# A change to a kernel

A Trainium2 kernel in Tile. Each change is traced through the code before it is run; then its result is given, and at the end why.

## The inputs

From the reference program:

~~~python
kernel_name = 'mk_decoder_postln_d1_seqx_r2_1d0daa'
~~~

The reference program's inputs, by name, type and shape:

~~~text
x: float32 [8, 224, 512]
ctx_768: float32 [8, 750, 384]
L0_attn_norm_w: float32 [512]
L0_attn_Wq: float32 [512, 1024]
L0_attn_Wkv: float32 [512, 2048]
L0_attn_Wo: float32 [1024, 512]
L0_attn_q_gamma: float32 [16, 64]
L0_attn_k_gamma: float32 [16, 64]
L0_xattn_Wq: float32 [512, 1024]
L0_xattn_Wk: float32 [384, 1024]
L0_xattn_Wv: float32 [384, 1024]
L0_xattn_Wo: float32 [1024, 512]
L0_xattn_bo: float32 [512]
L0_ffn_w_gate: float32 [2048, 512]
L0_ffn_w_up: float32 [2048, 512]
L0_ffn_w_down: float32 [512, 2048]
~~~

## The kernel

This version passes the check below. Parts that the changes do not touch are left out, as marked.

~~~python
from contextlib import ExitStack
import concourse.bass as bass
import concourse.tile as tile
from concourse import mybir
from concourse._compat import with_exitstack
from concourse.masks import make_identity
F32 = mybir.dt.float32
BF16 = mybir.dt.bfloat16
AF = mybir.ActivationFunctionType
ALU = mybir.AluOpType
AX = mybir.AxisListType
PSUM = bass.MemoryType.PSUM
ENGINES = {
    mybir.EngineType.PE,
    mybir.EngineType.DVE,
    mybir.EngineType.Activation,
    mybir.EngineType.Pool,
}
B, S, DIM = 8, 224, 512
SC, CD = 750, 384
HEADS, DH = 16, 64
INNER = HEADS * DH
HID = 2048
P = 128
Q32 = 32
KEYS = ((0, P), (P, S - P))
NT = len(KEYS)
NX = B * S // P
KD = DIM // P
KC = CD // P
NPAIR = HEADS // 2
CT = 125
NCT = SC // CT
HALF = SC // 2
QH = 4
NCHUNK = 4
CHUNK = DIM * HID // P // NCHUNK
PIECE = 1024
SOFTCLAMP = 50.0
SCALE = DH**-0.5
RMS_EPS = 1.1920928955078125e-07
LN_EPS = 1e-5
CLIP = 1e-5
ROUND = 12582912.0
@with_exitstack
def decoder_block(ctx: ExitStack, tc: tile.TileContext, a: dict, out: bass.AP):
    nc = tc.nc
    const = ctx.enter_context(tc.tile_pool(name="const", bufs=1))
    resid = ctx.enter_context(tc.tile_pool(name="resid", bufs=1))
    wpool = ctx.enter_context(tc.tile_pool(name="weights", bufs=4))
    stat = ctx.enter_context(tc.tile_pool(name="stat", bufs=4))
    x = [resid.tile([P, DIM], F32, name=f"x{i}") for i in range(NX)]
    x_in = a["x"].rearrange("b s d -> (b s) d")
    x_out = out.rearrange("b s d -> (b s) d")
    def load_x(i):
        nc.sync.dma_start(out=x[i], in_=x_in[i * P : (i + 1) * P, :])
    def load_w(name, k, n, part=0):
        w = wpool.tile([P, k, n], F32, tag="w", name=name)
        src = a[name][:, part * n : (part + 1) * n].rearrange("(k p) n -> p k n", p=P)
        for c in range(0, n, 512):
            nc.sync.dma_start(out=w[:, :, c : c + 512], in_=src[:, :, c : c + 512])
        return w
    ws = [wpool.tile([P, KD, INNER], F32, tag="w", name=n) for n in ("wq", "wk", "wv")]
    def load_cols(j, c0, c1):
        name, at = (("attn_Wq", 0), ("attn_Wkv", 0), ("attn_Wkv", INNER))[j]
        src = a[name].rearrange("(k p) n -> p k n", p=P)
        nc.sync.dma_start(out=ws[j][:, :, c0:c1], in_=src[:, :, at + c0 : at + c1])
    norm_w = const.tile([P, KD, 1], F32, name="norm_w")
    nc.sync.dma_start(out=norm_w[:, :, 0], in_=a["norm_w"])
    load_x(0)
    load_cols(0, 0, P)
# ... lines 72 to 74 left out
    gam = const.tile([P, 2, NPAIR, 1], F32, name="gam")
    nc.sync.dma_start(out=gam[:, 0, :, 0], in_=a["q_gamma"])
    nc.sync.dma_start(out=gam[:, 1, :, 0], in_=a["k_gamma"])
    load_cols(2, 0, 512)
    for cols in ((P, 2 * P), (2 * P, INNER)):
        for j in range(2):
            load_cols(j, *cols)
    for i in range(4, NX // 2):
        load_x(i)
    load_cols(2, 512, INNER)
    wq, wk, wv = ws
    for i in range(NX // 2, NX):
        load_x(i)
    wo = load_w("attn_Wo", INNER // P, DIM)
    ident = const.tile([P, P], F32, name="ident")
    make_identity(nc, ident)
    ident16 = const.tile([P, P], BF16, name="ident16")
    nc.vector.tensor_copy(ident16, ident)
    mhalf = const.tile([P, 1], F32, name="mhalf")
    nc.gpsimd.memset(mhalf, -0.5)
    ones = const.tile([P, P], F32, name="ones")
    nc.gpsimd.memset(ones, 1.0)
    gscale = const.tile([P, 2, NPAIR, 1], F32, name="gscale")
    def rsqrt(y, v):
        nc.gpsimd.tensor_tensor(
            y, v, mhalf.to_broadcast([P, v.shape[-1]]), ALU.pow
        )
    def statistics(y, mv, ve):
        st = stat.tile([P, 6], F32, name="ln_st")
        nc.vector.bn_stats(st, y)
        nc.vector.bn_aggr(mv, st)
        nc.vector.tensor_scalar(ve, mv[:, 1:2], LN_EPS, None, ALU.add)
    def layernorm(tiles):
        n = len(tiles)
        mv = stat.tile([P, n, 2], F32, tag=f"ln_mv{n}", name="ln_mv")
        ve = stat.tile([P, n, 1], F32, tag=f"ln_ve{n}", name="ln_ve")
        rs = stat.tile([P, n, 1], F32, tag=f"ln_rs{n}", name="ln_rs")
        for j, i in enumerate(tiles):
            statistics(x[i], mv[:, j, :], ve[:, j, :])
        rsqrt(rs[:, :, 0], ve[:, :, 0])
        def scale():
            for j, i in enumerate(tiles):
                nc.vector.tensor_scalar(
                    x[i], x[i], mv[:, j, 0:1], rs[:, j, :], ALU.subtract, ALU.mult
                )
        return scale
    def pieces(i):
        at = i * P
        while at < (i + 1) * P:
            b = at // S
            n = min((i + 1) * P, (b + 1) * S) - at
            yield b, at - b * S, at - i * P, n
            at += n
# ... lines 128 to 130 left out
    completes = [range(S * b // P, S * (b + 1) // P) for b in range(B)]
    def key_pieces(i):
        for b, c, at, n in pieces(i):
            while n:
                kt = c // P
                row = c % P
                m = min([n, P - row] + [64 if s == 64 else 32 for s in (row, at) if s])
                yield b, kt, row, at, m
                c, at, n = c + m, at + m, n - m
    def project_out(ps, oT, w, i, name, pairs=(0, NPAIR), mm=None):
        if pairs[0] == 0:
            mm = ps.tile([P, DIM], F32, tag="mm", name=name)
# ... lines 143 to 155 left out
    G = 2 * S
    NG = B // 2
    NS = NG * NPAIR
    NB = S // Q32
    TAIL = G % P
# ... lines 161 to 163 left out
    with tc.tile_pool(name="a_sb", bufs=2) as sb, tc.tile_pool(
        name="a_mm", bufs=3, space=PSUM
    ) as ps_mm, tc.tile_pool(name="a_sc", bufs=2, space=PSUM) as ps_sc, tc.tile_pool(
        name="a_ov", bufs=1, space=PSUM
    ) as ps_ov, tc.manual_schedule(engines=ENGINES):
        xnT = sb.tile([P, KD, 2 * G], F32, name="xnT", bufs=1)
        rms = stat.tile([P, NX], F32, name="rms", bufs=1)
        rms_rs = stat.tile([P, NX], F32, name="rms_rs", bufs=1)
        trs, mms = {}, {}
        xn, qk, sq_qk, inv, v, oT, rcs = {}, {}, {}, {}, {}, {}, {}
        prs = [sb.tile([P, 2, NT, S], F32, name=f"pr{i}", bufs=1) for i in range(2)]
        for pr in prs:
            nc.gpsimd.memset(pr[KEYS[1][1] :, :, 1], 0.0)
        def square(i):
            sq = sb.tile([P, DIM], F32, name="sq_x", bufs=1)
            nc.scalar.activation(sq, x[i], AF.Square, accum_out=rms[:, i : i + 1])
        def rms_norms(i0, i1):
            r = rms[:, i0:i1]
            nc.vector.tensor_scalar(r, r, 1.0 / DIM, RMS_EPS, ALU.mult, ALU.add)
            rsqrt(rms_rs[:, i0:i1], r)
        def scale_x(i, eng=None):
            xn[i] = sb.tile([P, DIM], F32, name="xn")
            rs = rms_rs[:, i : i + 1]
            if eng is None:
                nc.scalar.activation(xn[i], x[i], AF.Identity, scale=rs)
            else:
                eng.tensor_scalar(xn[i], x[i], rs, None, ALU.mult)
        def transpose_xn(i):
            y = xn.pop(i)
            trs[i] = tr = ps_mm.tile([P, KD, P], F32, tag="mm", name="tr_x")
            for k in range(KD):
                nc.tensor.transpose(tr[:, k, :], y[:, k * P : (k + 1) * P], ident)
        def copy_xn(i):
            c = i * P % (2 * G)
            nc.vector.tensor_tensor(
                xnT[:, :, c : c + P], trs.pop(i), norm_w.to_broadcast([P, KD, P]),
                ALU.mult,
            )
        def project_qk(m):
            for w in range(2):
                block_qk(m, w, (0, G))
        def block_qk(m, w, cols):
            g, hp = divmod(m, NPAIR)
            c0, c1 = cols
            if (w, c0) == (0, 0):
                qk[m] = sb.tile([P, 2, G], F32, name="qk", bufs=3)
                sq_qk[m] = sb.tile([P, 2, G], F32, name="sq_qk")
            if c0 == 0:
                mms[w] = ps_mm.tile([P, G], F32, tag="mm", name="mm_qk")
# ... lines 213 to 224 left out
        def head_norms(m):
            quarter = sb.tile([P, 4 * NB], F32, name="nm_q", bufs=1)
# ... lines 227 to 230 left out
            other = sb.tile([P, 4 * NB], F32, name="nm_o", bufs=1)
# ... lines 232 to 238 left out
            inv[m] = sb.tile([P, 2, 2 * NB, 1], F32, name="nm_i")
            rsqrt(inv[m].rearrange("p w b o -> p (w b o)"), quarter)
        def scale_qk(m):
            rb, r = sq_qk.pop(m), inv.pop(m)
            for w in range(2):
                nc.vector.transpose(rb[:, w], r[:, w].to_broadcast([P, 2 * NB, Q32]))
            for w in range(2):
                nc.vector.scalar_tensor_tensor(
                    qk[m][:, w], qk[m][:, w], gscale[:, w, m % NPAIR, :], rb[:, w],
                    ALU.mult, ALU.mult,
                )
        def project_v(i, c):
            mm = ps_mm.tile([P, 512], F32, tag="mm", name="mm_v")
# ... lines 252 to 260 left out
            for b, kt, row, at, n in key_pieces(i):
                if (b, c) not in v:
                    v[b, c] = sb.tile([P, NT, 512], F32, name="v", bufs=6)
                nc.scalar.copy(v[b, c][row : row + n, kt, :], mm[at : at + n, :])
        def self_scores(m):
            qT, kT = qk[m][:, 0], qk[m][:, 1]
            scs = []
            for u in range(2):
                sc = ps_sc.tile([P, 2, 512], F32, name="sc_a")
# ... lines 270 to 291 left out
        def inverse_sums(m):
            quarter = sb.tile([P, 2, 2, NB, NT, P // Q32], F32, name="sm_q", bufs=1)
# ... lines 294 to 305 left out
            tot = sb.tile([Q32, 2, 2, NB], F32, name="sm_t", bufs=1)
# ... lines 307 to 310 left out
            isum = sb.tile([P, 2, 2 * NB, 1], F32, name="sm_i", bufs=1)
# ... lines 312 to 320 left out
            rcs[m] = sb.tile([P, 2, S], F32, name="rc_a", bufs=1)
# ... lines 322 to 328 left out
        def self_values(m):
            g, hp = divmod(m, NPAIR)
            ov = ps_ov.tile([P, 2, 256], F32, name="ov_a")
            for u in range(2):
                vt, pr = v[2 * g + u, hp // 4], prs[u]
                for kt, (_, n) in enumerate(KEYS):
                    for j in range(2):
                        h0, c = j * DH, (2 * hp + j) % 8 * DH
                        nc.tensor.matmul(
                            ov[h0 : h0 + DH, u, :S],
                            lhsT=vt[:n, kt, c : c + DH],
                            rhs=pr[:n, j, kt, :],
                            start=(kt == 0),
                            stop=(kt == NT - 1),
                        )
            oT[m] = sb.tile([P, 2, S], F32, name="oT", bufs=14)
            nc.vector.tensor_tensor(oT[m], ov[:, :, :S], rcs.pop(m), ALU.mult)
            if g % 2 == 0:
                if hp == 0:
                    tails[g] = sb.tile([P, NPAIR, TAIL], F32, name="oT_tail", bufs=1)
                nc.gpsimd.tensor_copy(tails[g][:, hp, :], oT[m][:, 1, S - TAIL :])
        def self_output(g, i, hp0=0, hp1=NPAIR):
            if hp0 == 0:
                outs[i] = ps_mm.tile([P, DIM], F32, tag="mm", name="mm_o")
            mm = outs[i]
            at = i * P - g * G
            for hp in range(hp0, hp1):
                o = oT[g * NPAIR + hp].rearrange("p u q -> p (u q)")
                if at < 0:
                    parts = ((0, tails[g - 1][:, hp, :]), (TAIL, o[:, : P - TAIL]))
                else:
                    parts = ((0, o[:, at : at + P]),)
                for row, lhsT in parts:
                    nc.tensor.matmul(
                        mm[row : row + lhsT.shape[-1], :],
                        lhsT=lhsT,
                        rhs=wo[:, hp, :],
                        start=(hp == 0),
                        stop=(hp == NPAIR - 1),
                    )
            if hp1 < NPAIR:
                return
            nc.vector.tensor_tensor(x[i], mm, x[i], ALU.add)
            due.append(i)
        tails, outs, due, scales = {}, {}, [], []
        for i in range(4):
            square(i)
        rms_norms(0, 1)
# ... lines 377 to 392 left out
        block_qk(0, 1, (0, G))
        nc.vector.tensor_scalar(gscale, gam, 1.0, DH**0.5, ALU.add, ALU.mult)
        head_norms(0)
        project_v(0, 0)
# ... lines 397 to 403 left out
        for m in range(NS):
            g, hp = divmod(m, NPAIR)
            if m > 0:
                self_values(m - 1)
            self_scores(m)
            for i in due:
                scales.append(layernorm([i]))
            due.clear()
            if m + 1 < NS:
                scale_qk(m + 1)
            if m + 2 < NS:
                project_qk(m + 2)
            sums = inverse_sums(m)
            next(sums)
            if m + 2 < NS:
                head_norms(m + 2)
            c = 1 - hp // 4
            tiles = opened[g + hp // 4] if g + hp // 4 < NG else ()
            if hp % 4 < len(tiles):
                project_v(tiles[hp % 4], c)
            for _ in sums:
                pass
            for f in scales:
                f()
            scales.clear()
            ahead = opened[g + 1] if g + 1 < NG else ()
            if 2 <= hp < 2 + len(ahead):
                transpose_xn(ahead[hp - 2])
                copy_xn(ahead[hp - 2])
            if hp in out_at[g]:
                self_output(g - 1, closed[g - 1][out_at[g].index(hp)])
            if hp == 0:
                for i in ahead:
                    square(i)
                if ahead:
                    rms_norms(ahead[0], ahead[-1] + 1)
            if 1 <= hp < 1 + len(ahead):
                scale_x(ahead[hp - 1])
            if m == NS - 3:
                xwk = load_w("xattn_Wk", KC, INNER)
                xwq = load_w("xattn_Wq", KD, INNER)
                xwv = load_w("xattn_Wv", KC, INNER)
        last = closed[NG - 1]
        for i in last[:2]:
            self_output(NG - 1, i, 0, NPAIR - 1)
        self_values(NS - 1)
        for i in last[:2]:
            self_output(NG - 1, i, NPAIR - 1)
        for i in last[2:]:
            self_output(NG - 1, i)
        for i in due:
            layernorm([i])()
    wmean = const.tile([P, 3], F32, name="wmean")
    wscale = const.tile([P, 3], F32, name="wscale")
    parts = const.tile([P, 3, NCHUNK], F32, name="w_parts")
    dram = ctx.enter_context(tc.tile_pool(name="dram", bufs=1, space=bass.MemoryType.DRAM))
    ternary = [dram.tile([P, NCHUNK, CHUNK], BF16, name=f"tern{i}") for i in range(3)]
    wdeq = const.tile([P, 3], F32, name="wdeq")
    rounder = const.tile([P, 1], F32, name="rounder")
    nc.vector.memset(rounder, ROUND)
    unrounder = const.tile([P, 1], F32, name="unrounder")
    nc.vector.memset(unrounder, -ROUND)
    ln_mv = const.tile([P, NX, 2], F32, name="ln_mvs")
    ln_ve = const.tile([P, NX, 1], F32, name="ln_ves")
    ln_rs = const.tile([P, NX, 1], F32, name="ln_rss")
    x_mx = const.tile([P, NX, 1], F32, name="x_mx")
    x_qs = const.tile([P, NX, 1], F32, name="x_qs")
    x_deq = const.tile([P, NX, 2], F32, name="x_deq")
    quant = ctx.enter_context(tc.tile_pool(name="quant", bufs=1, reuse_waits="tile"))
    xqTs = {}
    def roots(i0, i1):
        rsqrt(ln_rs[:, i0:i1, 0], ln_ve[:, i0:i1, 0])
    def normalise_x(i):
        nc.vector.tensor_scalar(
            x[i], x[i], ln_mv[:, i, 0:1], ln_rs[:, i, :], ALU.subtract, ALU.mult
        )
        nc.vector.tensor_reduce(
            x_mx[:, i, :], x[i], AX.X, ALU.max, apply_absolute_value=True
        )
    def row_scale(qs, mx):
        nc.vector.tensor_scalar(mx, mx, CLIP, None, ALU.max)
        nc.vector.reciprocal(qs, mx)
        nc.vector.tensor_scalar(qs, qs, 127.0, None, ALU.mult)
    def row_scales(i0, i1):
        mx = x_mx[:, i0:i1, 0]
        row_scale(x_qs[:, i0:i1, 0], mx)
        for j in range(2):
            nc.vector.tensor_scalar(
                x_deq[:, i0:i1, j], mx, wdeq[:, j : j + 1], None, ALU.mult
            )
    def quantise_x(i):
        r = quant.tile([P, DIM], F32, name="xq_r")
        nc.scalar.activation(r, x[i], AF.Identity, bias=rounder, scale=x_qs[:, i, :])
        q = quant.tile([P, DIM], BF16, name="xq_q")
        nc.scalar.activation(q, r, AF.Identity, bias=unrounder)
        xqTs[i] = quant.tile([P, KD, P], BF16, name="xqT", bufs=3)
        nc.sync.dma_start_transpose(out=xqTs[i], in_=q)
    with tc.tile_pool(name="c_sb", bufs=2, reuse_waits="tile") as sb, tc.tile_pool(
        name="c_mm", bufs=7, space=PSUM, reuse_waits="tile"
    ) as ps_mm, tc.tile_pool(
        name="c_ov", bufs=1, space=PSUM, reuse_waits="tile"
    ) as ps_ov, tc.manual_schedule(engines=ENGINES):
        def load_context(b):
            cT = sb.tile([P, KC, SC], F32, name="cT", bufs=1)
            nc.sync.dma_start(
                out=cT, in_=a["ctxT"][b].rearrange("(k p) s -> p k s", p=P)
            )
            return cT
        cT = load_context(0)
        xwo = load_w("xattn_Wo", INNER // P, DIM)
        bo = sb.tile([P, DIM], F32, name="bo", bufs=1)
        nc.sync.dma_start(out=bo, in_=a["xattn_bo"].partition_broadcast(P))
        stage = sb.tile([P, 2, CHUNK], F32, name="w_stage", bufs=1)
        oT = sb.tile([P, NPAIR, 2 * S], F32, name="coT", bufs=1)
        mx = sb.tile([P, 2, S], F32, name="cmx", bufs=1)
        nc.vector.memset(mx, -3.0e38)
        csm = sb.tile([P, 2, S], F32, name="csm", bufs=1)
        nc.vector.memset(csm, 0.0)
        xT = {}
        def stage_chunk(i, c, s):
            name = ("w_gateT", "w_upT", "w_downT")[i]
            kk = (HID // P if i == 2 else KD) // NCHUNK
            nc.sync.dma_start(
                out=stage[:, s, :].rearrange("p (k n) -> p k n", k=kk),
                in_=a[name].rearrange("(k p) n -> p k n", p=P)[:, c * kk : (c + 1) * kk, :],
            )
        def weight_sum(i, c, s):
            nc.scalar.activation(
                stage[:, s, :], stage[:, s, :], AF.Abs, accum_out=parts[:, i, c : c + 1]
            )
        def weight_means():
            tot = ps_mm.tile([P, 3, NCHUNK], F32, tag="mm", name="w_tot")
            nc.tensor.matmul(
                tot.rearrange("p i c -> p (i c)"),
                lhsT=ones,
                rhs=parts.rearrange("p i c -> p (i c)"),
                start=True,
                stop=True,
            )
            nc.vector.tensor_reduce(wmean, tot, AX.X, ALU.add)
            nc.vector.tensor_scalar(
                wmean, wmean, 1.0 / (DIM * HID), CLIP, ALU.mult, ALU.max
            )
            nc.vector.reciprocal(wscale, wmean)
            nc.vector.tensor_scalar(wdeq, wmean, 1.0 / 127.0, None, ALU.mult)
        def weight_round(i, c, s, h):
            piece = stage[:, s, h * PIECE : (h + 1) * PIECE]
            nc.scalar.activation(
                piece, piece, AF.Identity, bias=rounder, scale=wscale[:, i : i + 1]
            )
            return lambda: nc.vector.tensor_scalar(
                piece, piece, ROUND - 1.0, ROUND + 1.0, ALU.max, ALU.min
            )
        def weight_store(i, c, s, h):
            piece = stage[:, s, h * PIECE : (h + 1) * PIECE]
            w = sb.tile([P, PIECE], BF16, name="w_t", bufs=1)
            nc.scalar.activation(w, piece, AF.Identity, bias=unrounder)
            nc.sync.dma_start(
                out=ternary[i][:, c, h * PIECE : (h + 1) * PIECE], in_=w
            )
        def load_ternary(i, k, n):
            w = wpool.tile([P, k, n], BF16, tag="w", name=f"ternary{i}")
            nc.sync.dma_start(
                out=w.rearrange("p k n -> p (k n)"),
                in_=ternary[i].rearrange("p c n -> p (c n)"),
            )
            return w
        def weight_steps():
            chunks = [(i, c) for i in range(3) for c in range(NCHUNK)]
            stage_chunk(*chunks[0], 0)
            for n, (i, c) in enumerate(chunks):
                yield
                if n + 1 < len(chunks):
                    stage_chunk(*chunks[n + 1], (n + 1) % 2)
                weight_sum(i, c, n % 2)
            yield
            stage_chunk(*chunks[0], 0)
            weight_means()
            before = None
            for n, (i, c) in enumerate(chunks):
                for h in range(CHUNK // PIECE):
                    yield
                    if before:
                        weight_store(*before)
                    if h == 0 and n + 1 < len(chunks):
                        stage_chunk(*chunks[n + 1], (n + 1) % 2)
                    before = (i, c, n % 2, h)
                    late.append(weight_round(*before))
            yield
            weight_store(*before)
        def transpose_x(b):
            for i in needs[b]:
                tr = ps_mm.tile([P, KD, P], F32, tag="mm", name="tr_x1")
                for k in range(KD):
                    nc.tensor.transpose(
                        tr[:, k, :], x[i][:, k * P : (k + 1) * P], ident
                    )
                for pb, c, at, n in pieces(i):
                    if pb not in xT:
                        xT[pb] = sb.tile([P, KD, S], F32, name="xT")
                    nc.scalar.copy(xT[pb][:, :, c : c + n], tr[:, :, at : at + n])
        VN = QH * DH
        def values(cT, g, v, half):
            for c0, n in ((3 * half, 2), (3 * half + 2, 1)):
                mm = ps_mm.tile([CT, 2, VN], F32, tag="mm", name="mm_v")
                for i in range(n):
                    c = c0 + i
                    for k in range(KC):
                        nc.tensor.matmul(
                            mm[:, i, :],
                            lhsT=cT[:, k, c * CT : (c + 1) * CT],
                            rhs=xwv[:, k, g * VN : (g + 1) * VN],
                            start=(k == 0),
                            stop=(k == KC - 1),
                        )
                nc.scalar.copy(v[:, c0 : c0 + n, :], mm[:, 0:n, :])
        def keys(cT, hp, kT, c):
            mm = ps_mm.tile([P, HALF], F32, tag="mm", name="mm_k")
            for k in range(KC):
                nc.tensor.matmul(
                    mm,
                    lhsT=xwk[:, k, hp * P : (hp + 1) * P],
                    rhs=cT[:, k, c * HALF : (c + 1) * HALF],
                    start=(k == 0),
                    stop=(k == KC - 1),
                )
            nc.scalar.copy(kT[:, c * HALF : (c + 1) * HALF], mm)
        def queries(xT, hp):
            qT = sb.tile([P, S], F32, name="cqT")
            mm = ps_mm.tile([P, S], F32, tag="mm", name="mm_q")
            for k in range(KD):
                nc.tensor.matmul(
                    mm,
                    lhsT=xwq[:, k, hp * P : (hp + 1) * P],
                    rhs=xT[:, k, :],
                    start=(k == 0),
                    stop=(k == KD - 1),
                )
            nc.vector.tensor_scalar(qT, mm, SCALE, None, ALU.mult)
            return qT
        def scores(kT, qT):
            pT = sb.tile([CT, 2, NCT, S], F32, name="cpT")
            m2 = sb.tile([CT, 2, 2, S], F32, name="cm2", bufs=1)
            for c2 in range(NCT // 2):
                sc = [
                    ps_mm.tile([CT, 2, S], F32, tag="mm", name=f"sc_c{j}")
                    for j in range(2)
                ]
                for i in range(2):
                    ct = 2 * c2 + i
                    for j in range(2):
                        h0 = j * DH
                        nc.tensor.matmul(
                            sc[j][:, i, :],
                            lhsT=kT[h0 : h0 + DH, ct * CT : (ct + 1) * CT],
                            rhs=qT[h0 : h0 + DH, :],
                            start=True,
                            stop=True,
                        )
                for j in range(2):
                    nc.scalar.copy(pT[:, j, 2 * c2 : 2 * c2 + 2, :], sc[j])
                    if c2 > 0:
                        nc.vector.tensor_tensor(
                            m2[:, j], sc[j], pT[:, j, 0:2, :] if c2 == 1 else m2[:, j],
                            ALU.max,
                        )
            nc.vector.tensor_tensor(
                mx[:CT], m2[:, :, 0, :], m2[:, :, 1, :], ALU.max
            )
            return pT
        def across(first, last):
            kinds = slice(1 if last else 0, 1 if first else 2)
            quarter = sb.tile([P, 2, 2 * NB], F32, name="mx_r", bufs=1)
            for k, y, op in ((0, mx, ALU.max), (1, csm, ALU.add))[kinds]:
                nc.vector.tensor_reduce(
                    quarter[:, k], y.rearrange("p j (b c) -> p (j b) c", c=Q32), AX.X, op,
                    apply_transpose=True,
                )
            side = sb.tile([Q32, 2, 2 * NB, P // Q32], F32, name="mx_s", bufs=1)
            for g in range(P // Q32):
                nc.vector.tensor_copy(
                    side[:, kinds, :, g], quarter[g * Q32 : (g + 1) * Q32, kinds]
                )
            res = sb.tile([P, 4, NB, 1], F32, name="mx_n")
            if not last:
                nc.vector.tensor_reduce(
                    res[:Q32, 1:3, :, 0].rearrange("p j b -> p (j b)"), side[:, 0], AX.X,
                    ALU.max, negate=True,
                )
            if not first:
                tot = sb.tile([Q32, 2, NB], F32, name="mx_t", bufs=1)
                nc.vector.tensor_reduce(
                    tot.rearrange("p j b -> p (j b)"), side[:, 1], AX.X, ALU.add
                )
                nc.vector.reciprocal(res[:Q32, 0:4:3, :, 0], tot)
            for g in range(1, P // Q32):
                lo, hi = (0, 3) if g == 1 else (1, 4)
                if first:
                    lo, hi = 1, 3
                elif last:
                    lo, hi = (0, 1) if g == 1 else (3, 4)
                own = slice(lo, hi)
                nc.vector.tensor_copy(
                    res[g * Q32 : (g + 1) * Q32, own, :, 0], res[:Q32, own, :, 0]
                )
            return res
        def negated_maxima(res):
            nm = ps_mm.tile([P, 2, S], F32, tag="mm", name="mx_b")
            nc.vector.transpose(
                nm.rearrange("p j q -> p (j q)"),
                res[:, 1:3].rearrange("p j b o -> p (j b) o").to_broadcast([P, 2 * NB, Q32]),
            )
            return nm
        def exponentials(pT, nm):
            psum = csm[:CT]
            for j in range(2):
                nc.vector.tensor_tensor(
                    pT[:, j],
                    pT[:, j],
                    nm[:CT, j]
                    .rearrange("p (o q) -> p o q", o=1)
                    .to_broadcast([CT, NCT, S]),
                    ALU.add,
                )
                nc.scalar.activation(pT[:, j], pT[:, j], AF.Exp)
                half = sb.tile([CT, NCT // 2, S], F32, name="csh", bufs=1)
                nc.gpsimd.tensor_tensor(half, pT[:, j, 0:3], pT[:, j, 3:6], ALU.add)
                nc.gpsimd.tensor_tensor(psum[:, j], half[:, 0], half[:, 1], ALU.add)
                nc.gpsimd.tensor_tensor(psum[:, j], psum[:, j], half[:, 2], ALU.add)
        def weighted(hp, pT, v):
            ov = ps_ov.tile([P, S], F32, name="ov_c")
            for ct in range(NCT):
                for j in range(2):
                    h0, hq = j * DH, (2 * hp + j) % QH
                    nc.tensor.matmul(
                        ov[h0 : h0 + DH, :],
                        lhsT=v[:, ct, hq * DH : (hq + 1) * DH],
                        rhs=pT[:, j, ct, :],
                        start=(ct == 0),
                        stop=(ct == NCT - 1),
                    )
            return ov
        def normalise(b, hp, ov, res):
            rc = sb.tile([P, S], F32, name="rc_c", bufs=1)
            for j in range(2):
                half = slice(j * DH, (j + 1) * DH)
                nc.vector.transpose(
                    rc[half], res[half, 3 * j].to_broadcast([DH, NB, Q32])
                )
            c = b % 2 * S
            nc.vector.tensor_tensor(oT[:, hp, c : c + S], ov, rc, ALU.mult)
        def cross_project(i, k0, k1):
            outs[i] = project_out(
                ps_mm, oT, xwo, i, "mm_co", (k0, k1), outs.get(i)
            )
        def cross_add(i):
            nc.gpsimd.tensor_tensor(x[i], x[i], bo, ALU.add)
            nc.vector.tensor_tensor(x[i], outs.pop(i), x[i], ALU.add)
            statistics(x[i], ln_mv[:, i, :], ln_ve[:, i, :])
        def cross_finish(i):
            cross_project(i, 0, NPAIR)
            cross_add(i)
        norm_at = {}
        for n, i0, i1 in ((4 * NPAIR + 2, 0, 7), (7 * NPAIR + 1, 7, NX - 3)):
            norm_at[n] = (roots, i0, i1)
            for i in range(i0, i1):
                norm_at[n + 1 + i - i0] = (normalise_x, i)
            norm_at[n + 1 + i1 - i0] = (row_scales, i0, i1)
        norm_at[6 * NPAIR] = (quantise_x, 0)
        norm_at[6 * NPAIR + 1] = (quantise_x, 1)
        units = [(b, hp) for b in range(B) for hp in range(NPAIR)]
        steps = weight_steps()
        kq, vs, outs = {}, {}, {}
        late = []
        def half_values(n):
            g = (n + 1) // 2
            if g < len(units) // 2:
                if (n + 1) % 2 == 0:
                    vs[g] = sb.tile([CT, NCT, VN], F32, name="cv")
                values(cT, g % (NPAIR // 2), vs[g], (n + 1) % 2)
        END_U = len(units) - 1
        for n in range(-1, len(units)):
            if n >= 0:
                b, hp = units[n]
                pT = scores(*kq.pop(n))
                res = across(n == 0, False)
                nm = negated_maxima(res)
                norm = norm_at.get(n)
                if norm is None or norm[0] is not roots:
                    next(steps, None)
            if n >= 1:
                ov = weighted(units[n - 1][1], got, vs[(n - 1) // 2])
            if n < END_U:
                nb, nhp = units[n + 1]
                if nhp == 0:
                    transpose_x(nb)
                kT = sb.tile([P, SC], F32, name="ckT")
                keys(cT, nhp, kT, 0)
            if n >= 0:
                exponentials(pT, nm)
                got = pT
            if n < END_U:
                keys(cT, nhp, kT, 1)
                kq[n + 1] = (kT, queries(xT[nb], nhp))
            if n >= 1:
                normalise(*units[n - 1], ov, res)
            if n < END_U:
                half_values(n)
                if nhp == NPAIR - 1 and nb + 1 < B:
                    cT = load_context(nb + 1)
            for f in late:
                f()
            late.clear()
            if n >= 0 and norm is not None:
                norm[0](*norm[1:])
            if n >= 1 and units[n - 1][1] == NPAIR - 1:
                for i in completes[units[n - 1][0]]:
                    if i != NX - 3:
                        cross_finish(i)
            if n == END_U - 1:
                wg = load_ternary(0, KD, HID)
                wu = load_ternary(1, KD, HID)
                wd = load_ternary(2, HID // P, DIM)
        cross_finish(NX - 3)
        cross_project(NX - 2, 0, NPAIR - 1)
        ov = weighted(units[END_U][1], got, vs[END_U // 2])
        normalise(*units[END_U], ov, across(False, True))
        cross_project(NX - 1, 0, NPAIR - 1)
        for i in (NX - 2, NX - 1):
            cross_project(i, NPAIR - 1, NPAIR)
            cross_add(i)
    with tc.tile_pool(name="f_sb", bufs=2, reuse_waits="tile") as sb, tc.tile_pool(
        name="f_mm", bufs=6, space=PSUM, reuse_waits="tile"
    ) as ps_mm, tc.tile_pool(
        name="f_dn", bufs=2, space=PSUM, reuse_waits="tile"
    ) as ps_dn, tc.manual_schedule(engines=ENGINES):
        hs, mhs, hqs, dns, deqs = {}, {}, {}, {}, {}
        NC = HID // 512
        END = NX - 1
        def gate_up(i, c):
            if c == 0:
                hs[i] = sb.tile([P, HID], F32, name="h")
                mhs[i] = stat.tile([P, NC], F32, name="mh_c")
            cols = slice(c * 512, (c + 1) * 512)
            acc = []
            for w in (wg, wu):
                mm = ps_mm.tile([P, 512], F32, tag="mm", name="mm_f")
                for k in range(KD):
                    nc.tensor.matmul(
                        mm,
                        lhsT=xqTs[i][:, k, :],
# ... lines 855 to 859 left out
            gate = sb.tile([P, 512], F32, name="gate", bufs=3)
# ... lines 861 to 869 left out
        def scale_h(i):
            mh = stat.tile([P, 1], F32, name="mh")
            nc.vector.tensor_reduce(
                mh, mhs[i] if i == END else hs[i], AX.X, ALU.max,
                apply_absolute_value=True,
            )
            qs = stat.tile([P, 1], F32, name="qs")
            row_scale(qs, mh)
            deq = stat.tile([P, 1], F32, name="deq2", bufs=6)
            nc.vector.tensor_scalar(deq, wdeq[:, 2:3], mh, None, ALU.mult)
            deqs[i] = qs, deq
        HALF_H = HID // 2
        def round_h(i):
            h, (qs, _) = hs[i], deqs[i]
            q = hqs[i] = sb.tile([P, HID], BF16, name="hq_q")
# ... lines 885 to 894 left out
        def quantise_h(i):
            h, q = hs.pop(i), hqs[i]
            nc.vector.tensor_scalar(
                q[:, HALF_H:], h[:, HALF_H:], ROUND, 127.0, ALU.subtract, ALU.min
            )
            hqT = sb.tile([P, HID // P, P], BF16, name="hqT", bufs=4)
            nc.sync.dma_start_transpose(out=hqT, in_=q)
            hqs[i] = hqT
        def quantise_end():
            h, (qs, _) = hs[END], deqs[END]
            q = hqs[END] = sb.tile([P, HID], BF16, name="hq_q")
# ... lines 906 to 915 left out
        def transpose_end():
            q = hqs[END]
            hqs[END] = hqT = sb.tile([P, HID // P, P], BF16, name="hqT", bufs=4)
            for g in range(2):
                tr = ps_mm.tile([P, 8, P], BF16, tag="mm", name="tr_hq")
                for j in range(8):
                    k = 8 * g + j
                    nc.tensor.transpose(tr[:, j, :], q[:, k * P : (k + 1) * P], ident16)
                nc.scalar.copy(hqT[:, 8 * g : 8 * g + 8, :], tr)
        def contract(i):
            hqT = hqs.pop(i)
            dns[i] = ps_dn.tile([P, DIM], F32, name="dn")
            for k in range(HID // P):
                nc.tensor.matmul(
                    dns[i],
                    lhsT=hqT[:, k, :],
                    rhs=wd[:, k, :],
                    start=(k == 0),
                    stop=(k == HID // P - 1),
                )
        groups = ((0, 6), (6, 9), (9, 12), (12, END), (END, NX))
        ready = []
        def add(i):
            _, deq = deqs.pop(i)
            nc.vector.scalar_tensor_tensor(
                x[i], dns.pop(i), deq, x[i], ALU.mult, ALU.add
            )
            statistics(x[i], ln_mv[:, i, :], ln_ve[:, i, :])
            for i0, i1 in groups:
                if i == i1 - 1:
                    roots(i0, i1)
                    ready.extend(range(i0, i1))
        def store(eng, n):
            for i in ready[:n]:
                eng.tensor_scalar(
                    x[i], x[i], ln_mv[:, i, 0:1], ln_rs[:, i, :], ALU.subtract, ALU.mult
                )
                nc.sync.dma_start(out=x_out[i * P : (i + 1) * P, :], in_=x[i])
            del ready[:n]
        LAG = 3
# ... lines 956 to 990 left out
):
# ... lines 992 to 994 left out
    def by_partition(v):
        return np.asarray(v).reshape(-1, P).T
# ... lines 997 to 1016 left out
    aps = {
        n: nc.dram_tensor(n, v.shape, mybir.dt.from_np(v.dtype), kind="ExternalInput").ap()
        for n, v in arrays.items()
    }
    out = nc.dram_tensor("out", (B, S, DIM), F32, kind="ExternalOutput").ap()
# ... lines 1022 to 1026 left out
~~~

## The check

Each version is built for the chip and then run in the instruction-level simulator with its race detector on. The run must end, and the outputs must be finite and agree with the reference within bounds. A version can fail by a data race, a semaphore race, a deadlock, NaN or inf, wrong values, a read of memory that it has not written, or a refusal by the build. The simulator fills memory that was never written with NaN and refuses most reads of bytes that still belong to an earlier tile. Tile gives a tile its slot at its first write; tiles of one tag take their slots in the order in which the code first writes them, while other ready work may be reordered; a deadlock over slots is found when the kernel is built.

## Change 1, to the kernel above

~~~diff
--- before.py
+++ after.py
@@ -1,4 +1,5 @@
 from contextlib import ExitStack
+from functools import partial
 import concourse.bass as bass
 import concourse.tile as tile
 from concourse import mybir
@@ -32,6 +33,7 @@
 CT = 125
 NCT = SC // CT
 HALF = SC // 2
+NSUM = 5
 QH = 4
 NCHUNK = 4
 CHUNK = DIM * HID // P // NCHUNK
@@ -85,7 +87,42 @@
     wq, wk, wv = ws
     for i in range(NX // 2, NX):
         load_x(i)
-    wo = load_w("attn_Wo", INNER // P, DIM)
+    dram = ctx.enter_context(tc.tile_pool(name="dram", bufs=1, space=bass.MemoryType.DRAM))
+    room = wpool.tile([P, KD * INNER], F32, tag="w", name="w_room")
+    sums_w = dram.tile([P, 2, NPAIR // 2, NSUM, P], F32, name="w_sums")
+    def room_load(j):
+        src = a[("xattn_Wk", "xattn_Wv")[j]].rearrange("(k p) n -> p k n", p=P)
+        nc.sync.dma_start(
+            out=room[:, : KC * INNER].rearrange("p (k n) -> p k n", k=KC), in_=src
+        )
+    def room_sums(j):
+        blk = room[:, : KC * INNER].rearrange("p (k g c n) -> p k c g n", k=KC, c=2, n=P)
+        o1, o2 = (
+            room[:, KC * INNER + i * 512 : KC * INNER + (i + 1) * 512].rearrange(
+                "p (g n) -> p g n", n=P
+            )
+            for i in range(2)
+        )
+        b = lambda k, c: blk[:, k, c]
+        sub = lambda y, p, q: nc.gpsimd.tensor_tensor(y, p, q, ALU.subtract)
+        sub(o1, b(0, 1), b(0, 0))
+        yield
+        sub(b(0, 1), b(1, 1), b(0, 1))
+        yield
+        sub(o2, b(1, 1), o1)
+        yield
+        sub(b(1, 0), b(1, 0), o2)
+        yield
+        sub(b(2, 1), b(2, 0), b(2, 1))
+        for i, y in enumerate((o1, o2, b(0, 1), b(1, 0), b(2, 1))):
+            nc.sync.dma_start(out=sums_w[:, j, :, i, :], in_=y)
+        yield
+    room_load(0)
+    room_steps = room_sums(0), room_sums(1)
+    wo = room.rearrange("p (k n) -> p k n", k=INNER // P)
+    def load_wo():
+        src = a["attn_Wo"].rearrange("(k p) n -> p k n", p=P)
+        nc.sync.dma_start(out=wo, in_=src)
     ident = const.tile([P, P], F32, name="ident")
     make_identity(nc, ident)
     ident16 = const.tile([P, P], BF16, name="ident16")
@@ -370,6 +407,36 @@
                 return
             nc.vector.tensor_tensor(x[i], mm, x[i], ALU.add)
             due.append(i)
+        ctx_even = xw = None
+        CTX = KC * SC + 4 * HALF
+        contexts = {}
+        def open_context(b, t):
+            contexts[b] = (
+                t[:, : KC * SC].rearrange("p (k r s) -> p k r s", k=KC, r=2),
+                t[:, KC * SC :].rearrange("p (i s) -> p i s", i=4),
+            )
+        def load_context(b):
+            nc.sync.dma_start(
+                out=contexts[b][0].rearrange("p k r s -> p k (r s)"),
+                in_=a["ctxT"][b].rearrange("(k p) s -> p k s", p=P),
+            )
+        def sum_context(b, i):
+            c, s = contexts[b]
+            y, p, q, op = (
+                (s[:, 0], c[:, 0, 1], c[:, 1, 1], ALU.add),
+                (s[:, 1], s[:, 0], c[:, 0, 0], ALU.subtract),
+                (s[:, 2], c[:, 0, 0], c[:, 0, 1], ALU.subtract),
+                (s[:, 3], c[:, 1, 0], s[:, 1], ALU.subtract),
+            )[i]
+            nc.gpsimd.tensor_tensor(y, p, q, op)
+        def load_blocks(j, g):
+            src = a[("xattn_Wk", "xattn_Wv")[j]].rearrange("(k p) n -> p k n", p=P)
+            c = 2 * g * P
+            nc.sync.dma_start(out=xw[:, j, 0:KC], in_=src[:, :, c : c + P])
+            nc.sync.dma_start(
+                out=xw[:, j, KC : KC + 2], in_=src[:, 1:KC, c + P : c + 2 * P]
+            )
+            nc.sync.dma_start(out=xw[:, j, KC + 2 :], in_=sums_w[:, j, g])
         tails, outs, due, scales = {}, {}, [], []
         for i in range(4):
             square(i)
@@ -439,10 +506,26 @@
                     rms_norms(ahead[0], ahead[-1] + 1)
             if 1 <= hp < 1 + len(ahead):
                 scale_x(ahead[hp - 1])
+            for _ in range({0: 2, 1: 3, 3: 2, 4: 3}.get(m, 0)):
+                next(room_steps[m // 3])
+            if m == 1:
+                room_load(1)
+            if m == 4:
+                load_wo()
             if m == NS - 3:
-                xwk = load_w("xattn_Wk", KC, INNER)
-                xwq = load_w("xattn_Wq", KD, INNER)
-                xwv = load_w("xattn_Wv", KC, INNER)
+                xw = wpool.tile([P, 2, KC + 2 + NSUM, P], F32, tag="w", name="xw")
+                xwq = wpool.tile([P, KD, INNER], F32, tag="w", name="xattn_Wq")
+                ctx_even = wpool.tile([P, CTX], F32, tag="w", name="ctx_even")
+                open_context(0, ctx_even)
+                load_context(0)
+                load_blocks(0, 0)
+                nc.sync.dma_start(
+                    out=xwq, in_=a["xattn_Wq"].rearrange("(k p) n -> p k n", p=P)
+                )
+                load_blocks(1, 0)
+            if m == NS - 1:
+                for i in range(4):
+                    sum_context(0, i)
         last = closed[NG - 1]
         for i in last[:2]:
             self_output(NG - 1, i, 0, NPAIR - 1)
@@ -456,7 +539,6 @@
     wmean = const.tile([P, 3], F32, name="wmean")
     wscale = const.tile([P, 3], F32, name="wscale")
     parts = const.tile([P, 3, NCHUNK], F32, name="w_parts")
-    dram = ctx.enter_context(tc.tile_pool(name="dram", bufs=1, space=bass.MemoryType.DRAM))
     ternary = [dram.tile([P, NCHUNK, CHUNK], BF16, name=f"tern{i}") for i in range(3)]
     wdeq = const.tile([P, 3], F32, name="wdeq")
     rounder = const.tile([P, 1], F32, name="rounder")
@@ -503,14 +585,11 @@
     ) as ps_mm, tc.tile_pool(
         name="c_ov", bufs=1, space=PSUM, reuse_waits="tile"
     ) as ps_ov, tc.manual_schedule(engines=ENGINES):
-        def load_context(b):
-            cT = sb.tile([P, KC, SC], F32, name="cT", bufs=1)
-            nc.sync.dma_start(
-                out=cT, in_=a["ctxT"][b].rearrange("(k p) s -> p k s", p=P)
-            )
-            return cT
-        cT = load_context(0)
+        ctx_odd = sb.tile([P, CTX], F32, name="ctx_odd", bufs=1)
+        for b in range(1, B):
+            open_context(b, (ctx_even, ctx_odd)[b % 2])
         xwo = load_w("xattn_Wo", INNER // P, DIM)
+        load_context(1)
         bo = sb.tile([P, DIM], F32, name="bo", bufs=1)
         nc.sync.dma_start(out=bo, in_=a["xattn_bo"].partition_broadcast(P))
         stage = sb.tile([P, 2, CHUNK], F32, name="w_stage", bufs=1)
@@ -575,7 +654,7 @@
                 yield
                 if n + 1 < len(chunks):
                     stage_chunk(*chunks[n + 1], (n + 1) % 2)
-                weight_sum(i, c, n % 2)
+                acts.append(partial(weight_sum, i, c, n % 2))
             yield
             stage_chunk(*chunks[0], 0)
             weight_means()
@@ -588,7 +667,7 @@
                     if h == 0 and n + 1 < len(chunks):
                         stage_chunk(*chunks[n + 1], (n + 1) % 2)
                     before = (i, c, n % 2, h)
-                    late.append(weight_round(*before))
+                    acts.append(lambda at=before: late.append(weight_round(*at)))
             yield
             weight_store(*before)
         def transpose_x(b):
@@ -603,31 +682,59 @@
                         xT[pb] = sb.tile([P, KD, S], F32, name="xT")
                     nc.scalar.copy(xT[pb][:, :, c : c + n], tr[:, :, at : at + n])
         VN = QH * DH
-        def values(cT, g, v, half):
-            for c0, n in ((3 * half, 2), (3 * half + 2, 1)):
-                mm = ps_mm.tile([CT, 2, VN], F32, tag="mm", name="mm_v")
-                for i in range(n):
-                    c = c0 + i
-                    for k in range(KC):
-                        nc.tensor.matmul(
-                            mm[:, i, :],
-                            lhsT=cT[:, k, c * CT : (c + 1) * CT],
-                            rhs=xwv[:, k, g * VN : (g + 1) * VN],
-                            start=(k == 0),
-                            stop=(k == KC - 1),
-                        )
-                nc.scalar.copy(v[:, c0 : c0 + n, :], mm[:, 0:n, :])
-        def keys(cT, hp, kT, c):
-            mm = ps_mm.tile([P, HALF], F32, tag="mm", name="mm_k")
-            for k in range(KC):
+        def half_products(b, j, product, dest):
+            (a11, a21), (a12, a22), (a13, a23) = (
+                [contexts[b][0][:, k, r] for r in range(2)] for k in range(KC)
+            )
+            s1, s2, s3, s4 = (contexts[b][1][:, i] for i in range(4))
+            b11, b21, b31, b22, b32, t1, t2, t3, t4n, dif = (
+                xw[:, j, i] for i in range(KC + 2 + NSUM)
+            )
+            c11, c12, c21, c22 = (dest(r, c) for r in range(2) for c in range(2))
+            part = lambda name: sb.tile([P, HALF + 9], F32, name=name, bufs=1)
+            like = lambda t: shaped(t, j)
+            m1, u2, u4 = (like(part(n)) for n in ("cm1", "cu2", "cu4"))
+            acc = [
+                like(ps_mm.tile([P, 512], F32, tag="mm", name=f"{'kv'[j]}_{n}"))
+                for n in ("x", "z", "w")
+            ]
+            x_, z_, w_ = acc
+            product(x_, a11, b11, True)
+            nc.scalar.copy(m1, x_)
+            product(z_, a12, b21, True)
+            product(z_, a13, b31, False)
+            nc.scalar.copy(c11, z_)
+            product(x_, s2, t2, False)
+            nc.scalar.copy(u2, x_)
+            product(w_, s3, t3, True)
+            product(w_, a23, b32, False)
+            nc.scalar.copy(c22, w_)
+            product(x_, s1, t1, False)
+            nc.scalar.copy(u4, x_)
+            nc.gpsimd.tensor_tensor(c11, c11, m1, ALU.add)
+            nc.gpsimd.tensor_tensor(c22, c22, u4, ALU.add)
+            yield
+            product(w_, a22, t4n, False)
+            product(w_, a23, dif, False)
+            nc.vector.tensor_tensor(c21, w_, u2, ALU.add)
+            product(x_, s4, b22, False)
+            product(x_, a13, b32, False)
+            nc.scalar.copy(c12, x_)
+            yield
+        def shaped(t, j):
+            if j == 0:
+                return t[:, :HALF]
+            return t[:CT, : NCT // 2 * P].rearrange("p (t n) -> p t n", n=P)
+        def key_product(mm, c, w, start):
+            nc.tensor.matmul(
+                mm, lhsT=w, rhs=c, start=start, stop=True, skip_group_check=True
+            )
+        def value_product(mm, c, w, start):
+            for t in range(NCT // 2):
                 nc.tensor.matmul(
-                    mm,
-                    lhsT=xwk[:, k, hp * P : (hp + 1) * P],
-                    rhs=cT[:, k, c * HALF : (c + 1) * HALF],
-                    start=(k == 0),
-                    stop=(k == KC - 1),
-                )
-            nc.scalar.copy(kT[:, c * HALF : (c + 1) * HALF], mm)
+                    mm[:, t, :], lhsT=c[:, t * CT : (t + 1) * CT], rhs=w,
+                    start=start and t == 0, stop=True, skip_group_check=True,
+                )
         def queries(xT, hp):
             qT = sb.tile([P, S], F32, name="cqT")
             mm = ps_mm.tile([P, S], F32, tag="mm", name="mm_q")
@@ -639,7 +746,7 @@
                     start=(k == 0),
                     stop=(k == KD - 1),
                 )
-            nc.vector.tensor_scalar(qT, mm, SCALE, None, ALU.mult)
+            nc.scalar.activation(qT, mm, AF.Identity, scale=SCALE)
             return qT
         def scores(kT, qT):
             pT = sb.tile([CT, 2, NCT, S], F32, name="cpT")
@@ -774,52 +881,76 @@
         units = [(b, hp) for b in range(B) for hp in range(NPAIR)]
         steps = weight_steps()
         kq, vs, outs = {}, {}, {}
-        late = []
-        def half_values(n):
-            g = (n + 1) // 2
-            if g < len(units) // 2:
-                if (n + 1) % 2 == 0:
-                    vs[g] = sb.tile([CT, NCT, VN], F32, name="cv")
-                values(cT, g % (NPAIR // 2), vs[g], (n + 1) % 2)
+        late, acts, spare = [], [], []
+        def turn_products(n):
+            if n % 2:
+                d = (n + 1) // 2
+                if d >= len(units) // 2:
+                    return iter(())
+                kT = sb.tile([P, 2, SC], F32, name="ckT", bufs=1)
+                for i in range(2):
+                    kq[n + 1 + i] = kT[:, i]
+                return half_products(
+                    units[n + 1][0], 0, key_product,
+                    lambda r, c: kT[:, c, r * HALF : (r + 1) * HALF],
+                )
+            v = vs[n // 2] = sb.tile([CT, NCT, VN], F32, name="cv", bufs=1)
+            return half_products(
+                units[n][0], 1, value_product,
+                lambda r, c: v[
+                    :, r * NCT // 2 : (r + 1) * NCT // 2, c * P : (c + 1) * P
+                ],
+            )
+        VN = QH * DH
         END_U = len(units) - 1
+        qTs = {}
+        transpose_x(0)
         for n in range(-1, len(units)):
             if n >= 0:
                 b, hp = units[n]
-                pT = scores(*kq.pop(n))
+                pT = scores(kq.pop(n), qTs.pop(n))
                 res = across(n == 0, False)
                 nm = negated_maxima(res)
                 norm = norm_at.get(n)
-                if norm is None or norm[0] is not roots:
+                if hp != NPAIR - 2 and (norm is None or norm[0] is not roots):
                     next(steps, None)
+                if hp == NPAIR - 2 and b + 1 < B:
+                    transpose_x(b + 1)
             if n >= 1:
                 ov = weighted(units[n - 1][1], got, vs[(n - 1) // 2])
+            products = turn_products(n)
+            next(products, None)
+            for f in acts:
+                f()
+            acts.clear()
             if n < END_U:
                 nb, nhp = units[n + 1]
-                if nhp == 0:
-                    transpose_x(nb)
-                kT = sb.tile([P, SC], F32, name="ckT")
-                keys(cT, nhp, kT, 0)
+                qTs[n + 1] = queries(xT[nb], nhp)
             if n >= 0:
                 exponentials(pT, nm)
                 got = pT
-            if n < END_U:
-                keys(cT, nhp, kT, 1)
-                kq[n + 1] = (kT, queries(xT[nb], nhp))
+            for _ in products:
+                pass
             if n >= 1:
                 normalise(*units[n - 1], ov, res)
-            if n < END_U:
-                half_values(n)
-                if nhp == NPAIR - 1 and nb + 1 < B:
-                    cT = load_context(nb + 1)
+            if n < END_U - 1:
+                d = (n + 1) // 2 + 1
+                if d < len(units) // 2:
+                    load_blocks((n + 1) % 2, d % (NPAIR // 2))
+            if n >= 0:
+                if hp == NPAIR - 2 and b + 2 < B:
+                    load_context(b + 2)
+                if 2 <= hp < 6 and b + 1 < B:
+                    sum_context(b + 1, hp - 2)
             for f in late:
                 f()
             late.clear()
             if n >= 0 and norm is not None:
                 norm[0](*norm[1:])
             if n >= 1 and units[n - 1][1] == NPAIR - 1:
-                for i in completes[units[n - 1][0]]:
-                    if i != NX - 3:
-                        cross_finish(i)
+                spare.extend(i for i in completes[units[n - 1][0]] if i != NX - 3)
+            if spare:
+                cross_finish(spare.pop(0))
             if n == END_U - 1:
                 wg = load_ternary(0, KD, HID)
                 wu = load_ternary(1, KD, HID)
~~~

### Trace

**Step 1. Hunks in order.**
- `NSUM = 5`, and `partial` is imported.
- `wo` becomes `room` (tag "w", 4096 f32). It stages cross weights, Pool combines them, and DMA puts the sums in DRAM `sums_w`. `load_wo` fills `room` later.
- `open_context`, `load_context`, `sum_context` and `load_blocks` are added. Tag "w" now holds `xw`, `xwq`, `ctx_even`.
- Self loop: `room_steps`, `room_load(1)`, `load_wo`, the three tiles at m = 29, and `sum_context(0, i)` at m = 31.
- Cross phase: `cT` goes and `ctx_odd` arrives. `weight_sum` and `weight_round` go through `acts`.
- `values` and `keys` become `half_products`, with PSUM x, z, w and SBUF `cm1`, `cu2`, `cu4`. The `queries` scaling moves to ScalarE.
- Loop: `ckT` and `cv` get one buffer. `transpose_x` moves to hp == NPAIR - 2. `spare` delays `cross_finish`.

**Step 2. Do the sums in `room` come out right?** `blk` splits 1024 columns into g = 4, c = 2, n = 128. `o1`, `o2` occupy 3072..4095 of 4096. The results are t1 = b12-b11, t3 = b22-b12 in b(0,1), t2 = b22-t1, b(1,0) = b21-t2, and b(2,1) = b31-b32. No block is reread after being overwritten in place. Trips: m = 0 takes 2, m = 1 takes 3, so the fifth issues the DMAs; `room_load(1)` follows. m = 3 and 4 do the same for j = 1, then `load_wo`. `self_output(g - 1, ...)` needs g ≥ 1, so m ≥ 8 reads the real `wo`. Written in time.

**Step 3. Is the seven-product algebra right?** s1 = a21+a22, s2 = s1-a11, s3 = a11-a21, s4 = a12-s2. c11 = a12·b21 + a13·b31 + m1. c22 = s3·t3 + a23·b32 + u4, with u4 = P1+s2·t2+s1·t1. c21 adds a22·t4n and a23·dif to w, then u2. c12 = u4 + s4·b22 + a13·b32. All four match the Winograd form plus the third K block. `load_blocks` fills xw 0..2 with b11, b21, b31, 3..4 with b22, b32, and 5..9 with t1, t2, t3, t4n, dif, the order of the unpacking.

**Step 4. PSUM flags.** For values, only t = 0 has start. By the Trainium skill's PSUM page, that clears the bank over the touched quadrants (125 partitions touch all four), so t = 1, 2 overwrite and later products add. x, z, w are `[P, 512]` f32, one bank each. `nm`, x, z, w and the query tile make five of seven slots. No trouble here.

**Step 5. Does `load_blocks` overwrite live weights?** n = -1: keys use j = 0, g = 0, then (0, 1) is loaded. n = 0: values, then (1, 1). n = 60 loads (1, 31 % 4 = 3) for n = 62. n = 61 gives d = 32, skipped. Each load is written after the reads it replaces.

**Step 6. Contexts.** Batch b is last read by values at hp = 6; `load_context(b + 2)` follows in the code. Sums for b+1 run at hp 2..5, before keys at hp = 7. Batch 0 is summed at m = 31. Closed.

**Step 7. `ckT` and `cv` with one buffer.** `scores` at n+1 and n+2 precede the new `kT`. At even n, `weighted` reads the old v before `turn_products` starts the new one. Closed by that order.

**Step 8. Weight steps.** The 14th `next` falls at n = 15 and runs `weight_means`; the last sum was run from `acts` at the 13th. The 39th falls at n = 44, before `load_ternary` at 62. `wdeq` is ready before `row_scales` at 42.

**Step 9. Late `cross_finish`.** Tiles 5 and 6 run at n = 32 and 33, before roots at 34; tile 10 at 56, before 57. Could the delayed second tile read `oT` after the other half is overwritten? Second tiles 2, 4, 6, 9 lie wholly in batches 1, 2, 3, 5, whose half is not being rewritten. Holds.

**Step 10. Space in the cross phase.** Fixed: x 28672, weights 65536, quant 6144, const about 2208, stat about 1216, together 103776. c_sb: `ctx_odd` 15008, bo 2048, stage 16384, coT 14336, cmx+csm 3584, w_t 2048, xT 7168, cqT 1792, cpT 21504, cm2 3584, mx_* 896, csh 2688, ckT 6016, cv 6144, cm1/cu2/cu4 4608, rc 896, together 108704. The total is 212480 against about 212,800. It fits by about 300 bytes on the printed tiles.

**Step 11. Is `xT` safe with `transpose_x` moved?** `xT[pb] = sb.tile([P, KD, S], F32, name="xT")` takes the pool's `bufs=2`. Tile 1 (rows 128..255) serves batches 0 and 1, so `transpose_x(0)` must write `xT[0]` and also `xT[1]`: both slots are taken. Batch 1 covers rows 224..447 and needs tile 3 (rows 384..511). `pieces(3)` yields 64 rows of batch 1 and 64 of batch 2, so transposing tile 3 also writes `xT[2]`. The definition of `needs` is left out, but batch 1's queries first run at n = 7, and the only earlier calls are `transpose_x(0)` and the one at n = 6. So `xT[2]` is first written at n = 6 or earlier.

**Step 12. Who still reads `xT[0]` then?** At n = 6, `transpose_x(b + 1)` precedes `qTs[n + 1] = queries(xT[nb], nhp)`, where units[7] = (0, 7), hence `xT[0]`. That read comes later in the code. `xT[2]` needs a third slot, and `xT[0]` cannot be released before this query. The old code transposed at n = 7, after that query.

**Step 13. Can the engines pass each other?** PE and Activation are in `manual_schedule(engines=ENGINES)`, so they keep the written order. ScalarE stands at `nc.scalar.copy(xT[pb]...)` for `xT[2]`. Behind it is `nc.scalar.copy(m1, x_)`. PE at n = 6 (even, real value products) must run `product(x_, s2, t2, False)`, which overwrites what that copy reads, before it reaches the queries. The circle: the `xT[2]` copy waits for the query matmuls on `xT[0]`; these stand behind the x_ product; that waits for the m1 copy; that stands behind the `xT[2]` copy. `reuse_waits="tile"` adds no slot. The circle does not depend on timing.

**Step 14. Weighing.** Algebra, weight rotation, contexts and the delayed projections hold. Space is close but fits. The `xT` slot circle at n = 6 is certain on every schedule and should be found when slots are assigned at build, before any values exist. The forecast is a deadlock.

Verdict before the run: it deadlocks (chance of passing: 4 in 100).

### Result

The version deadlocked.

~~~text
DeadlockException: Deadlock detected!
Tile xT_4264 (needed by I-4265, InstTensorCopy from kernel.py::683) is waiting for a slot of tag 'xT' (without tag= or offset=, a tile's tag is its name) of pool 'c_sb' (bufs=2); all of that tag's slots are held by xT_3406, xT_3414.
If the tiles on a line above must be live at the same time, raise bufs= for their tag or give some of them another tag.
  line 1153, in kernel: with tile.TileContext(nc) as tc:
~~~

## Trying a fix

Steps 11 to 13 found it: xT_4264 is `xT[2]`, waiting at n = 6; xT_3406 and xT_3414 are `xT[0]` and `xT[1]`. The transposes must follow the `queries` for (b, 7); by step 10's total, a third 3584-byte buffer would not fit.

~~~diff
--- before.py
+++ after.py
@@ -915,6 +915,4 @@
                 if hp != NPAIR - 2 and (norm is None or norm[0] is not roots):
                     next(steps, None)
-                if hp == NPAIR - 2 and b + 1 < B:
-                    transpose_x(b + 1)
             if n >= 1:
                 ov = weighted(units[n - 1][1], got, vs[(n - 1) // 2])
@@ -927,4 +925,6 @@
                 nb, nhp = units[n + 1]
                 qTs[n + 1] = queries(xT[nb], nhp)
+                if nhp == NPAIR - 1 and nb + 1 < B:
+                    transpose_x(nb + 1)
             if n >= 0:
                 exponentials(pT, nm)
~~~

The transposes stay in the same trip, but the last query on the older `xT` now precedes the copy that needs its slot, on PE and ScalarE alike. While `tr_x1` is written, `nm` and at most x, z, w and the query tile hold `mm` slots: six of seven. SBUF is unchanged. A later fault hidden by the deadlock, or the margin of about 300 bytes, is the main risk; a pass is likely. Chance of passing: 81 in 100.

The patched version passed the check.

The pass confirms that the reordering cures the fault for the check: `xT` keeps two slots, and the copy no longer precedes the query that frees one. It rests on the simulator; the patched version was not run on a chip. The patch gives up the chance to transpose ahead of that trip's first products and its query, yet still transposes one trip before the original.

## Why change 1 failed

Rule, from the message and the code: where engines keep the written order, the safe order writes the last reader of a tile before the write that needs its slot; a reader written later deadlocks when its queue, directly or through other queues, waits behind that write. Before the change, the transposes for a new batch were written in the trip after the last query of the batch before it, so the slot could always be released.

On a chip. The build stops while the instructions are being ordered, so no program exists and nothing reaches a chip.

The trace in hindsight. The verdict was right. Steps 11 to 13 decided it and hold. Recounted: `weight_means` at n = 15, the 39th `next` at n = 44, the last block load at n = 60, and the itemised 103776 + 108704 = 212480 bytes.

Step 11 met the left-out `needs`, but bounded it by the calls possible before n = 7. Step 10's 2208 and 1216 bytes for const and stat are the sums of the printed tiles, padded to 32 bytes; left-out lines could add to them. The patched version keeps the same tiles, so its pass settles that they fit, though not the exact margin. The pass also supports the algebra, the weight rotation, the contexts and the delayed projections, under the simulator's check.

To carry over. When a call that opens new tiles of a tag is moved earlier under fixed engine order, count every tile it opens, overlap pieces included, and check that the last reader of the tile to be displaced is still written before it.
